# A change to a kernel

A Trainium2 kernel in raw Bass. Each change is traced through the code before it is run; then its result is given, and at the end why.

## The inputs

From the reference program:

~~~python
kernel_name = 'mk_hybrid_d2_jaxref_r8_7d5246'
~~~

The reference program's inputs, by name, type and shape:

~~~text
L0_attn_a_x: float32 [1, 1024, 256]
L0_attn_a_Wq: float32 [256, 256]
L0_attn_a_Wk: float32 [256, 256]
L0_attn_a_Wv: float32 [256, 256]
L0_attn_a_Wo: float32 [256, 256]
L0_attn_b_w_in: float32 [1024, 256]
L0_attn_b_w_out: float32 [256, 512]
L0_attn_b_conv_w: float32 [512, 1, 4]
L0_attn_b_conv_b: float32 [512]
L0_attn_b_D: float32 [512]
L0_ffn_w12: float32 [8, 256, 256]
L0_ffn_w3: float32 [8, 256, 128]
L0_ffn_router_w: float32 [8, 256]
L0_ffn_expert_bias: float32 [8]
L0_ffn_sw1: float32 [1024, 256]
L0_ffn_sw2: float32 [1024, 256]
L0_ffn_sw3: float32 [256, 1024]
L1_attn_a_A_log: float32 [256, 16]
L1_attn_a_D: float32 [256]
L1_attn_a_x_proj_w: float32 [160, 256]
L1_attn_a_dt_proj_w: float32 [256, 128]
L1_attn_a_dt_proj_b: float32 [256]
L1_attn_b_Wq: float32 [256, 4096]
L1_attn_b_Wk: float32 [256, 512]
L1_attn_b_Wv: float32 [256, 512]
L1_attn_b_Wo: float32 [4096, 256]
L1_attn_b_q_norm_w: float32 [128]
L1_attn_b_k_norm_w: float32 [128]
L1_ffn_gate_w: float32 [16, 256]
L1_ffn_wg: float32 [16, 256, 128]
L1_ffn_wu: float32 [16, 256, 128]
L1_ffn_wd: float32 [16, 128, 256]
~~~

## The kernel

This version passes the check below. Parts that the changes do not touch are left out, as marked.

~~~python
from contextlib import ExitStack
import concourse.bass as bass
from concourse import mybir
F32 = mybir.dt.float32
F32R = mybir.dt.float32r
BF16 = mybir.dt.bfloat16
ALU = mybir.AluOpType
ACT = mybir.ActivationFunctionType
AX = mybir.AxisListType.X
P = 128
T, D = 1024, 256
NT = T // P
DC = D // P
HALF = 512
LN_EPS = 1e-5
E = 16
BIG = 1e30
class Steps:
    def __init__(self, eng, sem):
        self.eng, self.sem, self.n = eng, sem, 0
# ... lines 21 to 37 left out
        def sb(name, shape, dt=F32):
            return ctx.enter_context(nc.sbuf_tensor(name, shape, dt))
# ... lines 40 to 44 left out
        self.ident = sb("ident", [P, P])
        self.zeros = sb("zeros", [P, HALF], BF16)
        self.minus_half = sb("minus_half", [P, NT])
        self.acc = ctx.enter_context(nc.psum_tensor("acc", [P, 4, HALF], F32))
        self.aux = ctx.enter_context(nc.psum_tensor("aux", [P, 4, HALF], F32))
def start(i):
    return isinstance(i, int) and i == 0
def pipeline(eng, steps, stages, body, done=0, lead=None):
    lead = lead or max(max(lag for lag, _ in stages) + 2, 4)
    for n in range(done, lead):
        for lag, stage in stages:
            if n >= lag:
                stage(0, n - lag)
    rounds = (steps - lead) // body
    with eng.Fori(0, rounds) as i:
        for j in range(lead, lead + body):
            for lag, stage in stages:
                stage(i, j - lag)
    for j in range(lead, steps - body * rounds + lead):
        for lag, stage in stages:
            if j - lag < steps - body * rounds:
                stage(rounds, j - lag)
# ... lines 67 to 70 left out
        sem = ctx.enter_context(Sems(nc, "start"))
# ... lines 72 to 86 left out
class Norm:
    def __init__(self, nc, core, ctx, sem, tag, whole=True):
        def sb(name, shape, dt=F32):
            return ctx.enter_context(nc.sbuf_tensor(f"{tag}_{name}", shape, dt))
        self.core = core
        self.whole = whole
        self.stats = sb("ln_stats", [P, NT, 6])
        self.mv = sb("ln_mean_var", [P, NT, 2])
        self.rstd = sb("ln_rstd", [P, NT])
        self.xn = sb("ln_xn", [P, NT, D])
# ... lines 97 to 104 left out
        self.low_ready = sem("xnT_low_ready")
# ... lines 106 to 130 left out
    def gpsimd(self, pool):
        for q in range(NT // 2):
            two = slice(2 * q, 2 * q + 2)
            pool.wait_ge(self.var_ready, 2 * q + 2)
            pool.tensor_scalar(self.rstd[:, two], self.mv[:, two, 1], LN_EPS, None, ALU.add).then_inc(self.eps_added, 1)
            pool.wait_ge(self.eps_added, q + 1)
            pool.tensor_tensor(self.rstd[:, two], self.rstd[:, two], self.core.minus_half[:, two],
                               ALU.pow).then_inc(self.rstd_ready, 1)
# ... lines 139 to 158 left out
def ffn_layer(nc, core, tag, up_dram, down_dram, router_dram, bias_dram, comb_dram, shared):
    routed = E - shared
    UP = DC * 2 * P
    SLOTS = 4
    with ExitStack() as ctx:
        def sb(name, shape, dt=F32):
            return ctx.enter_context(nc.sbuf_tensor(f"{tag}_{name}", shape, dt))
        sem = ctx.enter_context(Sems(nc, tag))
        norm = Norm(nc, core, ctx, sem, tag)
# ... lines 168 to 173 left out
        high = sb("high", [P, SLOTS, HALF], F32R)
        low = sb("low", [P, SLOTS, HALF], F32R)
# ... lines 176 to 206 left out
        low_ready = sem("low_ready")
# ... lines 208 to 210 left out
        acc, aux = core.acc, core.aux
# ... lines 212 to 251 left out
            def weigh(i, j):
                pool.wait_ge(comb_in[j // 2 % 2], 32 * i + 16 * (j // 4) + 16)
                pool.wait_ge(hidden_ready, 8 * i + j + 1)
                if not (start(i) and j < SLOTS):
                    pool.wait_ge(low_ready, 8 * i + j - SLOTS + 1)
                pool.tensor_tensor(weighted[:, j % SLOTS], hidden[:, j % SLOTS],
                                   comb_all[:, j // 2 % 2, j % 2 * HALF:(j % 2 + 1) * HALF], ALU.mult).then_inc(weighted_ready, 1)
# ... lines 259 to 410 left out
TILE_ORDER = [0, 7, 1, 6, 2, 5, 3, 4]
RMS_EPS = 1e-6
def gqa_layer(nc, core, wq_dram, wkv_dram, wo_dram, norm_w_dram, cos_dram, sin_dram):
    with ExitStack() as ctx:
        def sb(name, shape, dt=F32):
            return ctx.enter_context(nc.sbuf_tensor(f"gqa_{name}", shape, dt))
        sem = ctx.enter_context(Sems(nc, "gqa"))
        norm = Norm(nc, core, ctx, sem, "gqa", whole=False)
# ... lines 419 to 424 left out
        ones = sb("ones", [P, 1])
        below = sb("below", [P, P], BF16)
        ident_b = sb("ident_b", [P, P], BF16)
# ... lines 428 to 438 left out
        probsT = sb("probsT", [P, 4, T])
        neg_max = sb("neg_max", [P, 16])
        bias = sb("bias", [P, 16])
        row_sum = sb("row_sum", [P, 16])
        row_inv = sb("row_inv", [P, 16])
# ... lines 444 to 452 left out
        made = sem("made")
# ... lines 454 to 482 left out
        scored = sem("scored")
        max_ready = sem("max_ready")
        bias_ready = sem("bias_ready")
        exp_done = sem("exp_done")
# ... lines 487 to 492 left out
        pv_done = sem("pv_done")
# ... lines 494 to 496 left out
        acc, aux = core.acc, core.aux
        TURN, WEIGH, OUT = 15, 18, 32
        def tile_of(j):
            return TILE_ORDER[j % NT]
        def wide(j):
            return tile_of(j) >= 4
        def width(j):
            return (tile_of(j) + 1) * P
        def flat(ap):
            return ap.rearrange("p a b -> p (a b)")
# ... lines 507 to 521 left out
        def steady(eng, stages, done=0):
# ... lines 523 to 556 left out
        def _(pool):
# ... lines 558 to 562 left out
            pool.affine_select(out=below[:, :], in_=below[:, :], compare_op=ALU.is_ge, fill=-BIG,
                               base=0, pattern=[[-1, P]], channel_multiplier=1).then_inc(made, 1)
# ... lines 565 to 594 left out
        def _(act):
# ... lines 596 to 628 left out
            def exp(i, j):
                act.wait_ge(bias_ready, 32 * i + j + 1)
                act.activation(probs[:, j % 4, 0:width(j)], scores(j), ACT.Exp, bias=bias[:, j % 16:j % 16 + 1],
                               scale=q_scale[:, j // NT % 2, tile_of(j):tile_of(j) + 1],
                               accum_out=row_sum[:, j % 16:j % 16 + 1]).then_inc(exp_done, 1)
            def scale_wide(i, j):
                if wide(j):
                    act.wait_ge(inv_ready, 32 * i + j + 1)
                    act.activation(probs[:, j % 4, 0:width(j)], probs[:, j % 4, 0:width(j)], ACT.Copy,
                                   scale=row_inv[:, j % 16:j % 16 + 1]).then_inc(wide_scaled, 1)
# ... lines 639 to 652 left out
        def _(dve):
# ... lines 654 to 701 left out
            def row_max(i, j):
                n = 32 * i + j
                dve.wait_ge(scored, n + 1)
                dve.tensor_reduce(neg_max[:, j % 16:j % 16 + 1], scores(j), AX, ALU.max, negate=True).then_inc(max_ready, 1)
                if j % NT == 0:
                    dve.wait_ge(q_scale_ready, 4 * i + j // NT + 1)
                dve.wait_ge(max_ready, n + 1)
                dve.tensor_tensor(bias[:, j % 16:j % 16 + 1], neg_max[:, j % 16:j % 16 + 1],
                                  q_scale[:, j // NT % 2, tile_of(j):tile_of(j) + 1], ALU.mult).then_inc(bias_ready, 1)
# ... lines 711 to 747 left out
        def _(pe):
# ... lines 749 to 800 left out
            def sum_squares(i, j):
                if j % NT == 5:
                    pe.wait_ge(squared, 2 * (4 * i + j // NT) + 2)
                    if not (start(i) and j < NT):
                        pe.wait_ge(exp_done, 32 * i + j - 8)
# ... lines 806 to 809 left out
            def score(i, j):
# ... lines 811 to 819 left out
                else:
                    pe.wait_ge(exp_done, n - 1)
# ... lines 822 to 828 left out
                pe.matmul(scores(j)[:, t * P:(t + 1) * P], ident_b[:, :], below[:, :], start=False, stop=True).then_inc(scored, 1)
# ... lines 830 to 847 left out
            def weigh(i, j):
                t = tile_of(j)
                g = j // NT % KV
                pair = 16 * i + j // 2
                if j % NT < 2 and not (start(i) and j < NT):
                    pe.wait_ge(oT_copied, 2 * (4 * i + j // NT) - 1 + j % NT)
                if wide(j):
                    pe.wait_ge(first_copied, pair + 1)
                    pe.wait_ge(rest_copied, 2 * pair + 2)
                else:
                    pe.wait_ge(rest_copied, 2 * pair + 1)
                for s in range(t + 1):
                    last = pe.matmul(aux[:, 2 + t // 4, t % 4 * P:(t % 4 + 1) * P], v[:, g, s, :], probsT[:, j % 4, s * P:(s + 1) * P],
                                     start=(s == 0), stop=(s == t))
                last.then_inc(pv_done, 1)
            def out(i, j):
# ... lines 864 to 873 left out
                if not (start(i) and wo_index(i, j) == 0):
                    pe.wait_ge(added, wo_index(i, j))
                for m in range(2):
                    slot = 2 * (p % 2) + m
                    last = pe.matmul(acc[:, 3, 0:D], oT[:, slot, t * P:(t + 1) * P], wo[:, slot, :], start=m == 0, stop=m == 1)
                last.then_inc(wo_done, 1)
            steady(pe, [(4, project), (4, sum_squares), (12, score), (OUT, out), (TURN, turn), (WEIGH, weigh)])
# ... lines 881 to 893 stand in the diff
        sem = ctx.enter_context(Sems(nc, "mat"))
        norm = Norm(nc, core, ctx, sem, "mat", whole=False)
        w = sb("w", [P, DC, 3 * D])
# ... lines 897 to 1046 stand in the diff
                pool.tensor_tensor(v_m, v_m, weight[:, 2 * q:2 * q + 2, :].unsqueeze(3).to_broadcast([P, 2, H0, HD0]),
                                   ALU.mult).then_inc(weighted, 1)
        @block.scalar
        def _(act):
            act.wait_ge(w_in, 48)
            for k in range(DC):
                act.activation(w_high[:, k, :], w[:, k, :], ACT.Copy).then_inc(w_high_ready, 1)
            norm.scalar(act)
            for n, m in enumerate(HALVES):
                act.wait_ge(projected, n + 1)
                act.activation(high[:, m, :], flat(acc[:, 2 * (n % 2):2 * (n % 2) + 2, :]), ACT.Copy).then_inc(high_ready, 1)
# ... lines 1058 to 1093 stand in the diff
        def _(dve):
            norm.vector(dve)
            for k in range(DC):
                dve.wait_ge(w_high_ready, k + 1)
                dve.tensor_tensor(w_low[:, k, :], w[:, k, :], w_high[:, k, :].bitcast(F32), ALU.subtract).then_inc(w_low_ready, 1)
            for n, m in enumerate(HALVES):
# ... lines 1100 to 1133 stand in the diff
                two = slice(2 * q, 2 * q + 2)
                v_m = v_masked[:, two, :].rearrange("p t (h d) -> p t h d", d=HD0)
                s.then(dve.tensor_tensor(v_m, v_m, out[:, two, :, 0:HD0], ALU.add))
                dve.tensor_tensor(v_m, v_m, weight[:, two, :].unsqueeze(3).to_broadcast([P, 2, H0, HD0]),
                                  ALU.mult).then_inc(out_ready, 1)
            for t in range(NT):
                dve.wait_ge(wo_done, t + 1)
                dve.tensor_tensor(core.x[:, t, :], core.x[:, t, :], aux[:, t % 4, 0:D], ALU.add).then_inc(added, 1)
        @block.tensor
        def _(pe):
            norm.tensor(pe)
            pe.wait_ge(norm.low_ready, NT // 2)
            pe.wait_ge(w_low_ready, DC)
            for n, m in enumerate(HALVES):
                if n >= 2:
                    pe.wait_ge(low_ready, n - 1)
                for h in range(2):
                    for k in range(DC):
                        cols = slice(m * P, (m + 1) * P)
                        tokens = slice(h * HALF, (h + 1) * HALF)
                        for c, (a, b) in enumerate(three(w_high[:, k, cols], w_low[:, k, cols],
                                                         core.xnT_high[:, k, tokens], core.xnT_low[:, k, tokens])):
                            last = pe.matmul(acc[:, 2 * (n % 2) + h, :], a, b, start=k + c == 0, stop=(k, c) == (DC - 1, 2))
                last.then_inc(projected, 1)
            for t in range(NT):
                for k in range(DC):
                    tokens = slice(t * P, (t + 1) * P)
                    for c, (a, b) in enumerate(three(core.xnT_high[:, k, tokens], core.xnT_low[:, k, tokens],
                                                     w_high[:, k, 2 * D:], w_low[:, k, 2 * D:])):
# ... lines 1163 to 1252 stand in the diff
                for t in (2 * q, 2 * q + 1):
# ... lines 1254 to 1260 stand in the diff
                    pe.wait_ge(added, t - 3)
                for k in range(DC):
                    last = pe.matmul(aux[:, t % 4, 0:D], outT[:, k, t * P:(t + 1) * P], wo[:, k, :],
                                     start=(k == 0), stop=(k == DC - 1))
                last.then_inc(wo_done, 1)
INNER, TAPS = 512, 4
NC = INNER // P
def conv_layer(nc, core, in_dram, out_dram, channel_dram):
    with ExitStack() as ctx:
        def sb(name, shape, dt=F32):
            return ctx.enter_context(nc.sbuf_tensor(f"conv_{name}", shape, dt))
        sem = ctx.enter_context(Sems(nc, "conv"))
        norm = Norm(nc, core, ctx, sem, "conv", whole=False)
# ... lines 1274 to 1276 left out
        w_out = sb("w_out", [P, NC, D])
# ... lines 1278 to 1298 left out
        acc, aux = core.acc, core.aux
# ... lines 1300 to 1310 left out
        def _(act):
            norm.scalar(act)
            act.wait_ge(w_in_in, 16)
            for f in range(NC):
                act.activation(w_in_high[:, f], w_in[:, f], ACT.Copy).then_inc(w_high_ready, 1)
            for f in range(NC + 1):
                if f < NC:
# ... lines 1318 to 1320 left out
                    act.activation(xi[:, f % 2, TAPS - 1:], aux[:, 0:2, :].rearrange("p a b -> p (a b)"),
                                   ACT.Copy).then_inc(xi_ready, 1)
# ... lines 1323 to 1333 left out
        def _(dve):
# ... lines 1335 to 1340 left out
            for f in range(NC + 1):
                if f < NC:
# ... lines 1343 to 1345 left out
                    dve.tensor_scalar(conv[:, f % 2], xi[:, f % 2, 0:T], channel[:, f, 0:1], None, ALU.mult).then_inc(tap, 1)
                    for k in range(1, TAPS):
                        dve.wait_ge(tap, (TAPS - 1) * f + k)
                        dve.scalar_tensor_tensor(conv[:, f % 2], xi[:, f % 2, k:k + T], channel[:, f, k:k + 1],
                                                 conv[:, f % 2], ALU.mult, ALU.add).then_inc(tap if k < TAPS - 1 else conv_ready, 1)
# ... lines 1351 to 1390 left out
def scan_layer(nc, core, in_dram, bc_dram, dt_dram, channel_dram, a_log_dram):
    with ExitStack() as ctx:
        def sb(name, shape, dt=F32):
            return ctx.enter_context(nc.sbuf_tensor(f"scan_{name}", shape, dt))
        sem = ctx.enter_context(Sems(nc, "scan"))
        norm = Norm(nc, core, ctx, sem, "scan")
        ROWS = 2 * STATE
# ... lines 1398 to 1402 left out
        pick = sb("pick", [P, ROWS, P], BF16)
        low = sb("low", [P, T])
        parts = sb("parts", [P, T], BF16)
# ... lines 1406 to 1417 left out
        made = sem("made")
        a_ready = sem("a_ready")
        low_done = sem("low_done")
        low_ready = sem("low_ready")
# ... lines 1422 to 1442 left out
        acc, aux = core.acc, core.aux
# ... lines 1444 to 1451 left out
        def _(pool):
# ... lines 1453 to 1457 left out
            for q in range(3):
                pool.wait_ge(made, q + 2)
                pool.affine_select(out=pick[32 * q:32 * q + 32, :, :], in_=pick[32 * q:32 * q + 32, :, :],
                                   compare_op=ALU.not_equal, fill=1.0, base=0,
                                   pattern=[[-1, ROWS], [0, P]], channel_multiplier=1).then_inc(made, 1)
# ... lines 1463 to 1476 left out
        def _(act):
# ... lines 1478 to 1500 left out
            def make_decay(i, j):
# ... lines 1502 to 1504 left out
                for k in range(DC):
                    act.activation(decay[:, 2 * (j % 2) + k], delta[:, k], ACT.Exp,
                                   scale=a[:, k, bass.ds(n, 1)]).then_inc(decay_ready, 1)
# ... lines 1508 to 1559 left out
        def _(pe):
# ... lines 1561 to 1579 left out
            def spread(bank, row, done):
                for hf in range(2):
                    last = pe.matmul(aux[:, bank + hf, :], pick[:, bass.ds(row, 1), :].rearrange("p a m -> p (a m)"),
                                     parts[:, hf * HALF:(hf + 1) * HALF], start=True, stop=True)
                last.then_inc(done, 1)
# ... lines 1585 to 1618 left out
        core = Core(nc, ctx)
# ... lines 1620 to 1629 left out
def layouts(inputs):
    import numpy as np
    i = {k: np.asarray(v) for k, v in inputs.items()}
    def rows(w):
        return w.reshape(-1, P, w.shape[-1]).transpose(1, 0, 2)
# ... lines 1635 to 1683 left out
~~~

## The check

Each version is built for the chip and then run in the instruction-level simulator with its race detector on. The run must end, and the outputs must be finite and agree with the reference within bounds. A version can fail by a data race, a semaphore race, a deadlock, NaN or inf, wrong values, a read of memory that it has not written, or a refusal by the build. The simulator fills memory that was never written with NaN and refuses most reads of bytes that still belong to an earlier tile.

## Change 1, to the kernel above

~~~diff
--- before.py
+++ after.py
@@ -881,13 +881,46 @@
             for t in range(4):
                 out(STEPS // 32, t)
 H0, HD0 = 16, 16
-STACK = 4 * HD0
+PAIRS = H0 // 2
+STACK = 3 * HD0
+UNITS = 12
 def masked_attention_layer(nc, core, wq_dram, wk_dram, wv_dram, wo_dram):
     SCALE = 1.0 / T ** 0.5
-    STEPS0 = H0 * NT
-    SLOTS = 4
     HALVES = (0, 2, 1, 3)
-    LOADS = 9
+    LOADS = 6
+    LAG = 6
+    RING = 8
+    def q_units():
+        return [(t, c) for t in (7, 0, 6, 1, 5, 2, 4, 3) for c in range(1 + t // 4)]
+    def k_units():
+        return [(b, c) for b in range(NT) for c in range(b // 4, 2)]
+    def order():
+        steps, queries, keys = [], PAIRS * UNITS, PAIRS * UNITS
+        def key_unit(n):
+            if n < 0 or n >= keys:
+                return
+            steps.append(("key", n))
+            if n % 4 == 1 and n >= 5:
+                steps.append(("weigh", n // 4 - 1))
+            if n % 24 == 3 and n >= 24:
+                steps.append(("out", n // 24 - 1))
+        for n in range(queries):
+            steps.append(("query", n))
+            if n in (3, 7):
+                steps.append(("masked", n // 4))
+            if n % UNITS == 2 and n >= UNITS:
+                steps.append(("row", n // UNITS - 1))
+            key_unit(n - UNITS - LAG)
+        done = queries - UNITS - LAG
+        for n in range(done, keys):
+            key_unit(n)
+            if n == done + 1:
+                steps.append(("row", PAIRS - 1))
+        steps.append(("weigh", keys // 4 - 1))
+        steps.append(("out", keys // 24 - 1))
+        return steps
+    steps = order()
+    slotted = [x for x in steps if x[0] in ("query", "key", "row", "out")]
     with ExitStack() as ctx:
         def sb(name, shape, dt=F32):
             return ctx.enter_context(nc.sbuf_tensor(f"mat_{name}", shape, dt))
@@ -897,150 +930,138 @@
         w_high = sb("w_high", [P, DC, 3 * D], F32R)
         w_low = sb("w_low", [P, DC, 3 * D], F32R)
         wo = sb("wo", [P, DC, D])
-        ones = sb("ones", [P, P], F32R)
+        ones = sb("ones", [P, P])
         after = sb("after", [P, P])
-        below = sb("below", [P, P], BF16)
-        below_k = sb("below_k", [P, P], BF16)
-        ident_b = sb("ident_b", [P, P], BF16)
+        pick = sb("pick", [P, 2, P], BF16)
+        below = sb("below", [P, 2, P], BF16)
+        below_k = sb("below_k", [P, 2, P], BF16)
         top = sb("top", [P, NT])
         masked_keys = sb("masked_keys", [P, NT])
         v = sb("v", [P, NT, D])
-        v_now = sb("v_now", [P, SLOTS, NT, HD0 + 1])
+        v_now = sb("v_now", [P, H0, NT, HD0 + 1])
         v_later = sb("v_later", [P, NT, D])
         v_masked = sb("v_masked", [P, NT, D])
         high = sb("high", [P, 4, T], F32R)
         low = sb("low", [P, 4, T], F32R)
-        qk = sb("qk", [P, SLOTS, 2, T], F32R)
-        probsT = sb("probsT", [P, 4, T])
-        neg_max = sb("neg_max", [P, SLOTS, NT])
+        qk = sb("qk", [P, PAIRS, 2, T], F32R)
+        neg_max = sb("neg_max", [P, 2, 2, UNITS])
         bound = sb("bound", [P, H0, NT], F32R)
-        diag = sb("diag", [P, NT, P], F32R)
+        row = sb("row", [2 * NT, 2, P], F32R)
         weight = sb("weight", [P, NT, H0])
-        outT_head = sb("outT_head", [P, 2, T])
+        outT_head = sb("outT_head", [P, T])
         out = sb("out", [P, NT, H0, HD0 + 1])
-        outT = sb("outT", [P, DC, T])
+        outT = norm.xn[:, :, :].rearrange("p t d -> p (t d)").rearrange("p (k t) -> p k t", k=DC)
+        def probsT(n):
+            n = n % RING
+            return (high if n < 4 else low)[:, n % 4, :].bitcast(F32).rearrange("p (h t) -> p h t", h=2)
         made = sem("made")
         w_in = sem("w_in")
         w_high_ready = sem("w_high_ready")
         w_low_ready = sem("w_low_ready")
         wo_in = sem("wo_in")
+        ones_in = sem("ones_in")
         v_done = sem("v_done")
         v_ready = sem("v_ready")
         later_ready = sem("later_ready")
+        v_now_ready = sem("v_now_ready")
         v_masked_done = sem("v_masked_done")
         v_masked_ready = sem("v_masked_ready")
         projected = sem("projected")
         high_ready = sem("high_ready")
         low_ready = sem("low_ready")
-        qk_in = [sem(f"qk_in{s}") for s in range(SLOTS)]
-        scored = sem("scored")
+        qk_in = [sem(f"qk_in{p}") for p in range(PAIRS)]
+        query_scored = sem("query_scored")
         max_ready = sem("max_ready")
+        halves_met = sem("halves_met")
         bound_ready = sem("bound_ready")
-        diag_ready = sem("diag_ready")
-        max_spread = sem("max_spread")
-        max_row_ready = sem("max_row_ready")
+        row_turned = sem("row_turned")
+        row_ready = sem("row_ready")
+        row_in = [sem("row_in0"), sem("row_in1")]
         key_scored = sem("key_scored")
         exp_done = sem("exp_done")
-        v_now_ready = sem("v_now_ready")
-        pv_done = sem("pv_done")
+        weighed = sem("weighed")
         outT_copied = sem("outT_copied")
-        head_turned = sem("head_turned")
+        out_turned = sem("out_turned")
         out_copied = sem("out_copied")
         weight_ready = sem("weight_ready")
         weighted = sem("weighted")
         small = sem("small")
         out_ready = sem("out_ready")
-        out_turned = sem("out_turned")
+        outT_turned = sem("outT_turned")
         outT_ready = sem("outT_ready")
         wo_done = sem("wo_done")
         added = sem("added")
         acc, aux = core.acc, core.aux
-        def tile_of(j):
-            return TILE_ORDER[j % NT]
+        slots = [acc[:, 0:2, :], acc[:, 2:4, :], aux[:, 0:2, :]]
+        place = {x: i for i, x in enumerate(slotted)}
+        def slot(kind, n):
+            return slots[place[kind, n] % 3]
         def flat(ap):
             return ap.rearrange("p a b -> p (a b)")
-        def width(j):
-            return (tile_of(j) + 1) * P
-        def query_scores(j):
-            return (flat(acc[:, 1:3, :]) if tile_of(j) >= 4 else acc[:, 0, :])[:, 0:width(j)]
-        def key_width(j):
-            return (NT - tile_of(j)) * P
-        def key_scores(j):
-            return (flat(aux[:, 0:2, :]) if tile_of(j) < 4 else acc[:, 3, :])[:, 0:key_width(j)]
+        def query_unit(n):
+            t, c = q_units()[n % UNITS]
+            return n // UNITS, t, c, c * HALF, min((t + 1) * P, (c + 1) * HALF)
+        def key_unit(n):
+            b, c = k_units()[n % UNITS]
+            return n // UNITS, b, c, max(b * P, c * HALF), (c + 1) * HALF
         block = ctx.enter_context(nc.Block())
         @block.sync
         def _(sp):
             for n, w_dram in enumerate((wq_dram, wk_dram, wv_dram)):
                 sp.dma_start(w[:, :, n * D:(n + 1) * D], w_dram).then_inc(w_in, 16)
             sp.dma_start(wo[:, :, :], wo_dram).then_inc(wo_in, 16)
-            def copy(half, m):
-                for w, order in ((0, (high, high, low, low)), (1, (high, low, high, low))):
-                    for r, part in enumerate(order):
-                        rows = part[m * HD0:(m + 1) * HD0, bass.ds(2 * w + half, 1), :].rearrange("p a t -> p (a t)")
-                        sp.dma_start(qk[r * HD0:(r + 1) * HD0, m % SLOTS, w, :].bitcast(F32),
-                                     rows.bitcast(F32)).then_inc(qk_in[m % SLOTS], 16)
-                sp.dma_start(qk[STACK:STACK + 1, m % SLOTS, 0, :].bitcast(F32),
-                             qk[STACK + 1:STACK + 2, m % SLOTS, 0, :].bitcast(F32)).then_inc(qk_in[m % SLOTS], 16)
-            sp.wait_ge(made, 14)
-            sp.wait_ge(low_ready, 2)
-            for m in range(SLOTS):
-                copy(0, m)
-            for m in range(SLOTS, H0 // 2):
-                sp.wait_ge(key_scored, NT * (m - SLOTS + 1))
-                copy(0, m)
-            sp.wait_ge(low_ready, 4)
-            with sp.Fori(1, 2) as half:
-                for m in range(H0 // 2):
-                    sp.wait_ge(key_scored, STEPS0 // 2 * half + NT * (m - SLOTS + 1))
-                    copy(half, m)
+            sp.wait_ge(made, 1)
+            for g in range(2):
+                sp.dma_start(qk[64 * g + STACK:64 * g + STACK + 1, :, 1, :].bitcast(F32),
+                             outT_head[0:1, :].unsqueeze(1).to_broadcast([1, PAIRS, T])).then_inc(ones_in, 16)
+            def rows(p, side, r):
+                return [qk[64 * g + r * HD0:64 * g + (r + 1) * HD0, p, side, :].bitcast(F32) for g in range(2)]
+            for p in range(PAIRS):
+                sp.wait_ge(low_ready, 2 if p < PAIRS // 2 else 4)
+                half = p // 4
+                for side, parts in ((0, (high, high, low)), (1, (high, low, high))):
+                    for r, part in enumerate(parts):
+                        for g in range(2):
+                            a = (2 * (p % 4) + g) * HD0
+                            sp.dma_start(rows(p, side, r)[g], part[a:a + HD0, 2 * side + half, :].bitcast(F32)).then_inc(qk_in[p], 16)
+            for p in range(PAIRS):
+                sp.wait_ge(row_ready, p + 1)
+                for g in range(2):
+                    sp.dma_start(qk[64 * g + STACK:64 * g + STACK + 1, p, 0, :].rearrange("a (t q) -> (a t) q", t=NT).bitcast(F32),
+                                 row[g * NT:(g + 1) * NT, p % 2, :].bitcast(F32)).then_inc(row_in[p % 2], 16)
         @block.gpsimd
         def _(pool):
-            pool.memset(ones[:, :].bitcast(F32), 1.0).then_inc(made, 1)
+            pool.memset(outT_head[0:1, :], 1.0).then_inc(made, 1)
+            norm.gpsimd(pool)
+            pool.memset(ones[:, :], 1.0).then_inc(made, 1)
             pool.memset(after[:, :], 0.0).then_inc(made, 1)
-            pool.memset(below[:, :], 0.0).then_inc(made, 1)
-            pool.memset(below_k[:, :], 0.0).then_inc(made, 1)
+            pool.memset(pick[:, :, :], 0.0).then_inc(made, 1)
+            pool.memset(below[:, :, :], 0.0).then_inc(made, 1)
+            pool.memset(below_k[:, :, :], 0.0).then_inc(made, 1)
             pool.memset(top[:, :], 0.0).then_inc(made, 1)
             pool.iota(masked_keys[:, :], [[-P, NT]], base=T - 1, channel_multiplier=-1,
                       allow_small_or_imprecise_dtypes=True).then_inc(made, 1)
-            pool.tensor_copy(ident_b[:, :], core.ident[:, :]).then_inc(made, 1)
             pool.memset(v_now[:, :, :, HD0:HD0 + 1], 1.0).then_inc(made, 1)
-            norm.gpsimd(pool)
-            pool.wait_ge(made, 8)
+            pool.wait_ge(made, 9)
+            for g in range(2):
+                rows = slice(64 * g, 64 * g + 64)
+                pool.affine_select(out=pick[rows], in_=pick[rows], compare_op=ALU.not_equal, fill=1.0,
+                                   base=0, pattern=[[64, 2], [-1, P]], channel_multiplier=1).then_inc(made, 1)
+                pool.affine_select(out=below[rows], in_=below[rows], compare_op=ALU.is_ge, fill=-BIG,
+                                   base=0, pattern=[[64, 2], [-1, P]], channel_multiplier=1).then_inc(made, 1)
+                pool.affine_select(out=below_k[rows], in_=below_k[rows], compare_op=ALU.is_ge, fill=-BIG,
+                                   base=0, pattern=[[-64, 2], [1, P]], channel_multiplier=-1).then_inc(made, 1)
+            pool.affine_select(out=top[:, :], in_=top[:, :], compare_op=ALU.not_equal, fill=BIG,
+                               base=-(T - 1), pattern=[[P, NT]], channel_multiplier=1).then_inc(made, 1)
             pool.affine_select(out=after[:, :], in_=after[:, :], compare_op=ALU.is_ge, fill=1.0,
                                base=0, pattern=[[1, P]], channel_multiplier=-1).then_inc(made, 1)
-            pool.affine_select(out=below[:, :], in_=below[:, :], compare_op=ALU.is_ge, fill=-BIG,
-                               base=0, pattern=[[-1, P]], channel_multiplier=1).then_inc(made, 1)
-            pool.affine_select(out=below_k[:, :], in_=below_k[:, :], compare_op=ALU.is_ge, fill=-BIG,
-                               base=0, pattern=[[1, P]], channel_multiplier=-1).then_inc(made, 1)
-            pool.affine_select(out=top[:, :], in_=top[:, :], compare_op=ALU.not_equal, fill=BIG,
-                               base=-(T - 1), pattern=[[P, NT]], channel_multiplier=1).then_inc(made, 1)
-            pool.wait_ge(made, 12)
-            pool.memset(qk[STACK:P, :, :, :].bitcast(F32), 0.0).then_inc(made, 1)
-            pool.wait_ge(made, 13)
-            pool.memset(qk[STACK:STACK + 1, :, 1, :].bitcast(F32), 1.0).then_inc(made, 1)
-            pool.wait_ge(made, 14)
-            pool.memset(outT_head[:, :, :], 0.0).then_inc(made, 1)
             pool.memset(v_later[:, NT - 1, :], 0.0).then_inc(later_ready, 1)
             pool.wait_ge(v_ready, 4)
             for t in range(NT - 2, -1, -1):
                 pool.wait_ge(later_ready, NT - 1 - t)
                 pool.tensor_tensor(v_later[:, t, :], v_later[:, t + 1, :], v[:, t + 1, :], ALU.add).then_inc(later_ready, 1)
-            def prepare(i, s):
-                h = SLOTS * i + s
-                pool.wait_ge(bound_ready, h + 1)
-                if not (start(i) and s == 0):
-                    pool.wait_ge(max_spread, 2 * h)
-                pool.tensor_tensor(diag[:, :, :], core.ident[:, :].unsqueeze(1).to_broadcast([P, NT, P]),
-                                   bound[:, bass.ds(h, 1), :].rearrange("p a t -> p (a t)").bitcast(F32).unsqueeze(2).to_broadcast([P, NT, P]),
-                                   ALU.mult).then_inc(diag_ready, 1)
-                if not start(i):
-                    pool.wait_ge(pv_done, NT * (h - SLOTS + 1))
-                pool.tensor_copy(v_now[:, s, :, 0:HD0], v[:, :, bass.ds(HD0 * h, HD0)]).then_inc(v_now_ready, 1)
-            for s in range(SLOTS):
-                prepare(0, s)
-            with pool.Fori(1, H0 // SLOTS) as i:
-                for s in range(SLOTS):
-                    prepare(i, s)
+            for t in range(NT):
+                pool.tensor_copy(v_now[:, :, t, 0:HD0], v[:, t, :].rearrange("p (h d) -> p h d", d=HD0)).then_inc(v_now_ready, 1)
             pool.wait_ge(weight_ready, 2)
             for q in range(4):
                 v_m = v_masked[:, 2 * q:2 * q + 2, :].rearrange("p t (h d) -> p t h d", d=HD0)
@@ -1058,36 +1079,45 @@
             for q in range(4):
                 act.wait_ge(v_done, q + 1)
                 act.activation(v[:, 2 * q:2 * q + 2, :], aux[:, q, :].rearrange("p (t d) -> p t d", t=2), ACT.Copy).then_inc(v_ready, 1)
-            for n, q in enumerate(range(3, -1, -1)):
-                act.wait_ge(v_masked_done, n + 1)
-                act.activation(v_masked[:, 2 * q:2 * q + 2, :], aux[:, q, :].rearrange("p (t d) -> p t d", t=2),
-                               ACT.Copy).then_inc(v_masked_ready, 1)
-            def exp(i, j):
-                n = 32 * i + j
-                act.wait_ge(key_scored, n + 1)
-                if not (start(i) and j < 4):
-                    act.wait_ge(pv_done, n - 3)
-                act.activation(probsT[:, j % 4, 0:key_width(j)], key_scores(j), ACT.Exp, scale=SCALE).then_inc(exp_done, 1)
-            def copy_outT(i, j):
-                if j % NT >= NT - 2:
-                    c = j % NT - (NT - 2)
-                    act.wait_ge(pv_done, 32 * i + j + 1)
-                    if not (start(i) and j < 2 * NT):
-                        act.wait_ge(head_turned, 4 * i + j // NT - 1)
-                    act.activation(outT_head[0:HD0 + 1, j // NT % 2, c * HALF:(c + 1) * HALF], aux[0:HD0 + 1, 2 + c, :],
-                                   ACT.Copy).then_inc(outT_copied, 1)
-            def copy_out(i, j):
-                if j % NT == NT - 1:
-                    act.wait_ge(head_turned, 4 * i + j // NT + 1)
-                    act.activation(out[:, :, bass.ds(4 * i + j // NT, 1), :].rearrange("p t h d -> p t (h d)"),
-                                   acc[:, 3, 0:NT * (HD0 + 1)].rearrange("p (t d) -> p t d", d=HD0 + 1),
+            for kind, n in steps:
+                if kind == "masked":
+                    for q in (3 - 2 * n, 2 - 2 * n):
+                        act.wait_ge(v_masked_done, 4 - q)
+                        act.activation(v_masked[:, 2 * q:2 * q + 2, :], aux[:, 2 + q % 2, :].rearrange("p (t d) -> p t d", t=2),
+                                       ACT.Copy).then_inc(v_masked_ready, 1)
+                if kind == "row":
+                    act.wait_ge(row_turned, n + 1)
+                    if n >= 2:
+                        act.wait_ge(row_in[n % 2], 32 * (n // 2))
+                    act.activation(row[:, n % 2, :], slot("row", n)[0:2 * NT, 0, 0:P], ACT.Copy).then_inc(row_ready, 1)
+                if kind == "key":
+                    p, b, c, lo, hi = key_unit(n)
+                    act.wait_ge(key_scored, n + 1)
+                    if n < RING:
+                        for m in range(PAIRS):
+                            act.wait_ge(qk_in[m], 32 * LOADS)
+                    else:
+                        act.wait_ge(weighed, n - RING + 1)
+                    act.activation(probsT(n)[:, :, 0:hi - lo], slot("key", n)[:, :, 0:hi - lo], ACT.Exp, scale=SCALE).then_inc(exp_done, 1)
+                    if n == PAIRS * UNITS - 6:
+                        act.wait_ge(weight_ready, 1)
+                        act.activation(weight[:, :, :], weight[:, :, :], ACT.Exp, scale=SCALE).then_inc(weight_ready, 1)
+                    if n % 24 == 2 and n >= 24:
+                        copy_group(act, n // 24 - 1) if False else None
+                if kind == "out":
+                    for c in range(2):
+                        act.wait_ge(weighed, 24 * n + 24)
+                        if n == 0:
+                            act.wait_ge(ones_in, 32)
+                        else:
+                            act.wait_ge(out_turned, n)
+                        act.activation(outT_head[:, c * HALF:(c + 1) * HALF], aux[:, 2 + c, :], ACT.Copy).then_inc(outT_copied, 1)
+                    act.wait_ge(out_turned, n + 1)
+                    act.activation(out[:, :, 4 * n:4 * n + 4, :],
+                                   flat(slot("out", n)).rearrange("p (t h d) -> p t h d", t=NT, h=4)[:, :, :, 0:HD0 + 1],
                                    ACT.Copy).then_inc(out_copied, 1)
-            act.wait_ge(made, 15)
-            pipeline(act, STEPS0, [(2, copy_outT), (0, exp), (5, copy_out)], 32, lead=3 * NT)
-            act.wait_ge(weight_ready, 1)
-            act.activation(weight[:, :, :], weight[:, :, :], ACT.Exp, scale=SCALE).then_inc(weight_ready, 1)
             for q in range(4):
-                act.wait_ge(out_turned, q + 1)
+                act.wait_ge(outT_turned, q + 1)
                 act.activation(outT[:, :, 2 * q * P:(2 * q + 2) * P],
                                acc[:, q, :].rearrange("p (k t) -> p k t", k=DC), ACT.Copy).then_inc(outT_ready, 1)
         @block.vector
@@ -1100,34 +1130,28 @@
                 dve.wait_ge(high_ready, n + 1)
                 dve.tensor_tensor(low[:, m, :], flat(acc[:, 2 * (n % 2):2 * (n % 2) + 2, :]), high[:, m, :].bitcast(F32),
                                   ALU.subtract).then_inc(low_ready, 1)
-            def row_max(i, j):
-                n = 32 * i + j
-                t = tile_of(j)
-                s = j // NT % SLOTS
-                dve.wait_ge(scored, n + 1)
-                dve.tensor_reduce(neg_max[:, s, t:t + 1], query_scores(j), AX, ALU.max, negate=True).then_inc(max_ready, 1)
-                if j % NT == NT - 1:
+            dve.wait_ge(made, 17)
+            for n in range(PAIRS * UNITS):
+                p, t, c, a, z = query_unit(n)
+                dve.wait_ge(query_scored, n + 1)
+                dve.tensor_reduce(neg_max[:, p % 2, :, t + 4 * c], slot("query", n)[:, :, 0:z - a], AX, ALU.max,
+                                  negate=True).then_inc(max_ready, 1)
+                if n % UNITS == UNITS - 1:
+                    least = neg_max[:, p % 2, :, :]
                     dve.wait_ge(max_ready, n + 1)
-                    dve.tensor_tensor(bound[:, bass.ds(4 * i + j // NT, 1), :].rearrange("p a t -> p (a t)"),
-                                      neg_max[:, s, :], top[:, :], ALU.min).then_inc(bound_ready, 1)
-            def max_row(c):
-                def stage(i, j):
-                    if j % NT == NT - 1:
-                        dve.wait_ge(max_spread, 8 * i + 2 * (j // NT) + c + 1)
-                        dve.tensor_copy(qk[STACK:STACK + 1, j // NT % SLOTS, 0, c * HALF:(c + 1) * HALF],
-                                        acc[STACK:STACK + 1, 0, :]).then_inc(max_row_ready, 1)
-                return stage
-            dve.wait_ge(made, 12)
-            pipeline(dve, STEPS0, [(4, max_row(0)), (6, max_row(1)), (0, row_max)], 32, lead=3 * NT)
+                    dve.tensor_tensor(least[:, :, 4:8], least[:, :, 4:8], least[:, :, 8:12], ALU.min).then_inc(halves_met, 1)
+                    dve.wait_ge(halves_met, p + 1)
+                    dve.tensor_tensor(bound[:, 2 * p:2 * p + 2, :], least[:, :, 0:8],
+                                      top[:, :].unsqueeze(1).to_broadcast([P, 2, NT]), ALU.min).then_inc(bound_ready, 1)
             s = Steps(dve, small)
+            dve.wait_ge(bound_ready, PAIRS)
             dve.tensor_scalar(weight[:, :, :], bound[:, :, :].bitcast(F32).rearrange("p h t -> p t h"), 0.0, None, ALU.min).then_inc(weight_ready, 1)
             dve.wait_ge(weight_ready, 2)
             wide = [P, NT, H0]
             row_sum = out[:, :, :, HD0:HD0 + 1].rearrange("p t h a -> p t (h a)")
-            row_inv = norm.stats[:, :, :].rearrange("p t s -> p (t s)")
             dve.wait_ge(weighted, 4)
             s.then(dve.tensor_tensor(weight[:, :, :], weight[:, :, :], masked_keys[:, :].unsqueeze(2).to_broadcast(wide), ALU.mult))
-            dve.wait_ge(out_copied, H0)
+            dve.wait_ge(out_copied, H0 // 4)
             s.then(dve.tensor_tensor(weight[:, :, :], row_sum, weight[:, :, :], ALU.add))
             s.then(dve.reciprocal(weight[:, :, :], weight[:, :, :]))
             for q in range(4):
@@ -1163,90 +1187,109 @@
                         last = pe.matmul(aux[:, t // 2, t % 2 * D:(t % 2 + 1) * D], a, b, start=k + c == 0, stop=(k, c) == (DC - 1, 2))
                 if t % 2:
                     last.then_inc(v_done, 1)
-            pe.wait_ge(made, 14)
+            pe.wait_ge(made, 17)
             pe.wait_ge(low_ready, 4)
-            def sum_masked(tiles):
-                for t in tiles:
+            pe.wait_ge(v_ready, 4)
+            def free(kind, n):
+                i = place[kind, n]
+                if i < 3:
+                    return
+                was, m = slotted[i - 3]
+                if was == "query":
+                    pe.wait_ge(max_ready, m + 1)
+                elif was == "key":
+                    pe.wait_ge(exp_done, m + 1)
+                elif was == "row":
+                    pe.wait_ge(row_ready, m + 1)
+                else:
+                    pe.wait_ge(out_copied, m + 1)
+            def add_mask(s, at, mask):
+                for j in range(2):
+                    for g in range(2):
+                        rows = slice(64 * g, 64 * g + 64)
+                        last = pe.matmul(s[:, g, at:at + P], pick[rows, j, :], mask[rows, j, :], start=False, stop=j == 1)
+                return last
+            def query(n):
+                p, t, c, a, z = query_unit(n)
+                free("query", n)
+                if n % UNITS == 0:
+                    pe.wait_ge(qk_in[p], 32 * LOADS)
+                s = slot("query", n)
+                masked = c == t // 4
+                for g in range(2):
+                    rows = slice(64 * g, 64 * g + STACK)
+                    last = pe.matmul(s[:, g, 0:z - a], qk[rows, p, 0, t * P:(t + 1) * P], qk[rows, p, 1, a:z],
+                                     start=True, stop=not masked)
+                if masked:
+                    last = add_mask(s, t * P - a, below)
+                last.then_inc(query_scored, 1)
+            def turn_row(n):
+                free("row", n)
+                pe.wait_ge(bound_ready, n + 1)
+                pe.transpose(slot("row", n)[0:2 * NT, 0, 0:P],
+                             bound[:, 2 * n:2 * n + 2, :].bitcast(F32).rearrange("p h t -> p (h t)"),
+                             core.ident[:, :]).then_inc(row_turned, 1)
+            def key(n):
+                p, b, c, lo, hi = key_unit(n)
+                free("key", n)
+                if n == 0:
+                    pe.wait_ge(ones_in, 32)
+                if n % UNITS == 0:
+                    pe.wait_ge(row_in[p % 2], 32 * (p // 2) + 32)
+                s = slot("key", n)
+                masked = c == b // 4
+                for g in range(2):
+                    rows = slice(64 * g, 64 * g + STACK + 1)
+                    last = pe.matmul(s[:, g, 0:hi - lo], qk[rows, p, 1, b * P:(b + 1) * P], qk[rows, p, 0, lo:hi],
+                                     start=True, stop=not masked)
+                if masked:
+                    last = add_mask(s, 0, below_k)
+                last.then_inc(key_scored, 1)
+            def weigh(batch):
+                if batch == 0:
+                    pe.wait_ge(v_masked_ready, 4)
+                    pe.wait_ge(v_now_ready, NT)
+                    for c in range(2):
+                        pe.matmul(aux[:, 2 + c, :], core.zeros[:, 0:P], core.zeros[:, :], start=True, stop=True)
+                pe.wait_ge(exp_done, 4 * batch + 4)
+                for n in range(4 * batch, 4 * batch + 4):
+                    p, b, c, lo, hi = key_unit(n)
+                    if n % UNITS == 0 and p >= 2:
+                        pe.wait_ge(outT_copied, 2 * (p // 2))
+                    for g in range(2):
+                        q = 32 * (2 * (p % 2) + g)
+                        last = pe.matmul(aux[q:q + HD0 + 1, 2 + c, lo - c * HALF:hi - c * HALF], v_now[:, 2 * p + g, b, :],
+                                         probsT(n)[:, g, 0:hi - lo], start=b == 0, stop=b == 4 * c + 3, skip_group_check=True)
+                    last.then_inc(weighed, 1)
+            def turn_out(n):
+                free("out", n)
+                pe.wait_ge(outT_copied, 2 * n + 2)
+                for t in range(NT):
+                    last = pe.transpose(flat(slot("out", n))[:, t * P:(t + 1) * P], outT_head[:, t * P:(t + 1) * P], core.ident[:, :])
+                last.then_inc(out_turned, 1)
+            def sum_masked(n):
+                for t in range(7 - 4 * n, 3 - 4 * n, -1):
                     pe.wait_ge(later_ready, NT - t)
-                    out_t = aux[:, t // 2, t % 2 * D:(t % 2 + 1) * D]
+                    if n == 1 and t % 2:
+                        pe.wait_ge(v_masked_ready, 1 if t == 3 else 2)
+                    out_t = aux[:, 2 + t // 2 % 2, t % 2 * D:(t % 2 + 1) * D]
                     pe.matmul(out_t, after[:, :], v[:, t, :], start=True, stop=False)
-                    last = pe.matmul(out_t, ones[:, :].bitcast(F32), v_later[:, t, :], start=False, stop=True)
+                    last = pe.matmul(out_t, ones[:, :], v_later[:, t, :], start=False, stop=True)
                     if t % 2 == 0:
                         last.then_inc(v_masked_done, 1)
-            def score(i, j):
-                t = tile_of(j)
-                s = j // NT % SLOTS
-                if j % NT == 0:
-                    pe.wait_ge(qk_in[s], 16 * LOADS * (i + j // 32) + 16 * LOADS)
-                if not (start(i) and j < 2):
-                    pe.wait_ge(max_ready, 32 * i + j - 1)
-                if j % NT in (4, 6) and not (start(i) and j < NT):
-                    pe.wait_ge(max_row_ready, 8 * i + 2 * (j // NT) - 1 + (j % NT - 4) // 2)
-                for a in range(0, width(j), HALF):
-                    b = min(width(j), a + HALF)
-                    pe.matmul(query_scores(j)[:, a:b], qk[:, s, 0, t * P:(t + 1) * P], qk[:, s, 1, a:b],
-                              start=True, stop=b < width(j))
-                pe.matmul(query_scores(j)[:, t * P:(t + 1) * P], ident_b[:, :], below[:, :],
-                          start=False, stop=True).then_inc(scored, 1)
-            def spread(c, lag):
-                def stage(i, j):
-                    if j % NT == NT - 1:
-                        pe.wait_ge(diag_ready, 4 * i + j // NT + 1)
-                        now = 32 * i + j + lag
-                        pe.wait_ge(max_ready, min(now, STEPS0) if isinstance(i, int) else now)
-                        if c == 1:
-                            pe.wait_ge(max_row_ready, 8 * i + 2 * (j // NT) + 1)
-                        pe.matmul(acc[:, 0, :], ones[:, :], flat(diag[:, :, :])[:, c * HALF:(c + 1) * HALF],
-                                  start=True, stop=True).then_inc(max_spread, 1)
-                return stage
-            def score_keys(i, j):
-                b = tile_of(j)
-                s = j // NT % SLOTS
-                if j % NT == 0:
-                    pe.wait_ge(max_row_ready, 8 * i + 2 * (j // NT) + 2)
-                if start(i) and j < 2:
-                    pe.wait_ge(v_masked_ready, 4)
+            for kind, n in steps:
+                if kind == "query":
+                    query(n)
+                elif kind == "masked":
+                    sum_masked(n)
+                elif kind == "row":
+                    turn_row(n)
+                elif kind == "key":
+                    key(n)
+                elif kind == "weigh":
+                    weigh(n)
                 else:
-                    pe.wait_ge(exp_done, 32 * i + j - 1)
-                if j % NT == 5 and not (start(i) and j < NT):
-                    pe.wait_ge(out_copied, 4 * i + j // NT)
-                for a in range(0, key_width(j), HALF):
-                    z = min(key_width(j), a + HALF)
-                    pe.matmul(key_scores(j)[:, a:z], qk[:, s, 1, b * P:(b + 1) * P], qk[:, s, 0, b * P + a:b * P + z],
-                              start=True, stop=a > 0)
-                pe.matmul(key_scores(j)[:, 0:P], ident_b[:, :], below_k[:, :], start=False, stop=True).then_inc(key_scored, 1)
-            def weigh(i, j):
-                b = tile_of(j)
-                if j % NT == 0:
-                    pe.wait_ge(v_now_ready, 4 * i + j // NT + 1)
-                pe.wait_ge(exp_done, 32 * i + j + 1)
-                for c in range(b // 4, 2):
-                    if j % NT == 0 and not (start(i) and j < NT):
-                        pe.wait_ge(outT_copied, 8 * i + 2 * (j // NT) - 1 + c)
-                    lo = max(b * P, c * HALF)
-                    last = pe.matmul(aux[0:HD0 + 1, 2 + c, lo - c * HALF:HALF],
-                                     v_now[:, j // NT % SLOTS, b, :],
-                                     probsT[:, j % 4, lo - b * P:(c + 1) * HALF - b * P],
-                                     start=b == 0, stop=b == 4 * c + 3 if c == 0 else b == 4, skip_group_check=True)
-                last.then_inc(pv_done, 1)
-            def turn_head(i, j):
-                if j % NT == NT - 1:
-                    h = 4 * i + j // NT
-                    pe.wait_ge(outT_copied, 2 * h + 2)
-                    now = 32 * i + j + 5
-                    pe.wait_ge(exp_done, min(now, STEPS0) if isinstance(i, int) else now)
-                    pe.matmul(acc[:, 3, 0:NT * (HD0 + 1)], core.zeros[:, 0:P], core.zeros[:, 0:NT * (HD0 + 1)], start=True, stop=True)
-                    for t in range(NT):
-                        last = pe.transpose(acc[:, 3, t * (HD0 + 1):(t + 1) * (HD0 + 1)],
-                                            outT_head[0:HD0 + 1, j // NT % 2, t * P:(t + 1) * P], core.ident[0:HD0 + 1, 0:HD0 + 1])
-                    last.then_inc(head_turned, 1)
-            pe.wait_ge(v_ready, 4)
-            for n in range(NT):
-                score(0, n)
-                if n % 4 == 3:
-                    sum_masked(range(NT - n // 4 * 4 - 1, NT - n // 4 * 4 - 5, -1))
-            pipeline(pe, STEPS0, [(4, spread(0, 4)), (6, spread(1, 6)), (0, score), (19, turn_head), (14, score_keys), (16, weigh)],
-                     32, NT, 3 * NT)
+                    turn_out(n)
             pe.wait_ge(wo_in, 16)
             for q in range(NT // 2):
                 pe.wait_ge(out_ready, q + 1)
@@ -1254,7 +1297,7 @@
                     for k in range(DC):
                         last = pe.transpose(acc[:, q, (2 * k + t % 2) * P:(2 * k + t % 2 + 1) * P],
                                             v_masked[:, t, k * P:(k + 1) * P], core.ident[:, :])
-                last.then_inc(out_turned, 1)
+                last.then_inc(outT_turned, 1)
             for t in range(NT):
                 pe.wait_ge(outT_ready, t // 2 + 1)
                 if t >= 4:
~~~

### Trace

1. The hunks, in order.
 - Top: `PAIRS = 8`, `STACK = 48`, `UNITS = 12`, `LOADS = 6`, `LAG = 6`, `RING = 8`, and a static list `steps`; `slotted` holds its query, key, row and out entries.
 - Tiles: `pick`, `row` new; `qk` [P,8,2,T]; `v_now` for 16 heads; `probsT(n)` lies in `high`/`low`; `outT` lies in `norm.xn`; `ident_b`, `diag` gone. Semaphores renamed.
 - PSUM: three two-bank slots (acc 0-1, acc 2-3, aux 0-1); aux 2-3 hold the masked sums, then the head outputs.
 - sync: ones rows, q/k rows, and bound rows by DMA. gpsimd: masks by 64-row halves, all `v_now` at once.
 - scalar, tensor: walks of `steps`; vector: a loop over the query units; `out_turned` becomes `outT_turned` at the end.

2. Space. The mat tiles in bytes per partition: w, w_high, w_low 18432; wo 2048; ones, after, pick, below, below_k 2560; top and masked_keys 64; v, v_later, v_masked 24576; v_now 8704; high, low 32768; qk 65536; neg_max 192; bound 512; row 1024; weight 512; outT_head 4096; out 8704. The sum is 169728. Printed norm tiles add 192+64+32+8192 = 8480, giving 178208. The core's printed ident, zeros and minus_half add 1568; x and the two xnT halves add 24576 by their use, for 204352 against about 212,800. Lines 40 to 44 are left out; one further 8192-byte tile would give 212544, still inside. The total cannot be formed exactly, so no refusal is shown.

3. `made`. One memset of `outT_head[0:1]`, then eight more instructions reach 9, then six half-masks and two selects reach 17. `sp.wait_ge(made, 1)` can only be met by the first one, on one engine's stream. The selects wait for 9; DVE and PE wait for 17. It agrees.

4. Masks. For half g the select's value is p + 64j - m with p counted inside the slice; the scan layer's 32-row selects with `base=0` only make sense with that count. `pick` is 1 at m = p + 64j; `below` is -BIG where m > p + 64j; `below_k` where m < p + 64j. The sum over j = 0, 1 in `add_mask` gives the whole 128-row mask in each bank g. Each half g writes only bank g, so two row tiles never share a bank, which the Trainium skill's PSUM page forbids at one time. Closed.

5. q/k loads. For each pair, 2 sides × 3 parts × 2 halves × 16 = 192 = `32 * LOADS`, and only the full count is awaited. Pair 5: half 1, a = 32 and 48, heads 10 and 11. HALVES (0,2,1,3) makes low_ready 2 cover tiles 0 and 2, exactly what pairs 0 to 3 read. Queries use 48 rows, keys 49 with row 48: ones on side 1, the bound on side 0. No row beyond is read, so unfilled rows 49-63 do not matter.

6. Are `high`/`low` overwritten while DMAs still read them? Every exp with n < 8 waits for all eight `qk_in` totals. From n = 8 it waits `weighed` n - 7, the release of that ring slot. Closed.

7. Slots. `free` waits on the consumer of the entry three back: query by `max_ready`, key by `exp_done`, row by `row_ready`, out by `out_copied`. PE issues in `slotted` order, and each consumer handles its kind in order. The first three entries need the projection banks free: `low_ready` 4 and `v_ready` 4 are awaited.

8. Deadlock, first trips: query 11 completes bound 0; row 0 follows query 14; key 0 follows query 18 and waits `row_in[0]` 32, which needs only row_ready 1 and earlier loads. Middle: weigh 5 (keys 20-23) follows key 25; out 0 follows key 27; weigh 6 follows key 29 and waits `outT_copied` 2, produced by the scalar's out step before its key 28. Last: from key 78 on only keys remain; row 7 follows key 79 and is needed at key 84. From key 83 on, key n waits exp n-3, which needs `weighed` n-10; keys 78, 80 and 81 wait exp n-2, which needs `weighed` n-9; at least n-5 were issued. Weigh 23 then out 3 close it. No cycle.

9. `row` reuse. Row 2 waits `row_in[0]` 32, both DMAs of row 0, before writing; thus two generations never share the semaphore in flight. Key pair p waits 32*(p//2)+32. For p = 7: 128, four generations of 32. The DMA writes partition 48 or 112, which queries do not read. No race.

10. The destination `.rearrange("a (t q) -> (a t) q", t=NT)` folds a one-partition dim into a free dim. Does it reach other partitions? If a stays a count of one, the bytes are the 1024 of that row in t,q order, matching `row[g*8 + t]`. The Trainium skill's DMA page says the DGE takes the partition from dim 0, so a dim 0 that steps 128 elements is an odd operand. How the builder encodes it is not printed; it stays a risk, not a finding.

11. DVE maxima. Index t + 4c runs 0-7 for c = 0 and 8-11 for c = 1; the min of 4:8 with 8:12 joins tiles 4-7, after `max_ready`; `halves_met` orders the next read. Each of the 12 cells is written by one `tensor_reduce` per pair.

12. Masked sums. t = 7, 6 go to bank 3; 5, 4 to bank 2; t = 3 waits `v_masked_ready` 1 and t = 1 waits 2. The scalar reads q = 3, 2, 1, 0 after done 1 to 4, banks 3, 2, 3, 2. Agreed.

13. `weigh`. Heads go to partitions 0, 32, 64, 96 of aux 2 and 3, 17 rows each. The zero matmul, after `v_masked_ready` 4, fills rows 17-31 of each quadrant, which `outT_head` then copies. Does one head's start clear another's bits? The PSUM page puts the zero region at bank × quadrant, and each head owns its quadrant. b = 0 covers all 512 columns for both c, so later starts overwrite old groups. Group 1 waits `outT_copied` 2. Column tiles at 96 are legal by the TensorE page.

14. `turn_out` gives column t*128 + 32h + d; the read `[:, :, :, 0:17]` puts head 4n + h in `out`. `outT_head` is rewritten after `out_turned` n, first after `ones_in` 32, so the ones DMA has read it. Good.

15. Tail. Weight's exp sits at key 90, after weight_ready 1, which needs only queries. DVE waits `out_copied` 4; PE's final transposes follow `out_ready`, so acc is free. `norm.xn` was last read before the projections. `copy_group` is undefined but sits in the untaken arm of `if False`.

16. Weighing: no ordering, count or value fault was found. The riskiest access is the exp into `high`/`low`, closed by `act.wait_ge(qk_in[m], 32 * LOADS)`. The remaining doubts are the folded DMA operand and unseen tile sizes. The forecast is a pass.

Verdict before the run: it passes the check (chance of passing: 72 in 100).

### Result

The version was refused by the build.

~~~text
AssertionError: Cannot rearrange SBTensorHandle or PSumTensorHandle across different partitions
  line 1724, in kernel: build(nc, aps, out)
  line 1664, in build: masked_attention_layer(nc, core, a["a0_wq"], a["a0_wk"], a["a0_wv"], a["a0_wo"])
  line 1008, in masked_attention_layer: @block.sync
  line 1030, in _: sp.dma_start(qk[64 * g + STACK:64 * g + STACK + 1, p, 0, :].rearrange("a (t q) -> (a t) q", t=NT).bitcast(F32),
~~~

## Trying a fix

The build refuses a rearrange "across different partitions" at line 1030, in the sync loop of the bound rows. Step 10 doubted this operand but left it a risk. `"a (t q) -> (a t) q"` turns the single partition `64 * g + STACK` with 1024 elements into dim 0 of 8 and 128 columns, so `t`, a free dimension, becomes part of the partition dimension. The source does hold 8 partitions, of 128 elements each. A repair has to copy each of the 8 rows into its own 128 columns, with one partition on both sides, and count the extra completions: 16 DMAs a pair make 256. Both waits on `row_in` need that count. No other printed rearrange folds a free dimension into the partitions.

~~~diff
--- before.py
+++ after.py
@@ -1028,6 +1028,7 @@
                 sp.wait_ge(row_ready, p + 1)
                 for g in range(2):
-                    sp.dma_start(qk[64 * g + STACK:64 * g + STACK + 1, p, 0, :].rearrange("a (t q) -> (a t) q", t=NT).bitcast(F32),
-                                 row[g * NT:(g + 1) * NT, p % 2, :].bitcast(F32)).then_inc(row_in[p % 2], 16)
+                    for t in range(NT):
+                        sp.dma_start(qk[64 * g + STACK:64 * g + STACK + 1, p, 0, t * P:(t + 1) * P].bitcast(F32),
+                                     row[g * NT + t:g * NT + t + 1, p % 2, :].bitcast(F32)).then_inc(row_in[p % 2], 16)
         @block.gpsimd
         def _(pool):
@@ -1089,5 +1090,5 @@
                     act.wait_ge(row_turned, n + 1)
                     if n >= 2:
-                        act.wait_ge(row_in[n % 2], 32 * (n // 2))
+                        act.wait_ge(row_in[n % 2], 32 * NT * (n // 2))
                     act.activation(row[:, n % 2, :], slot("row", n)[0:2 * NT, 0, 0:P], ACT.Copy).then_inc(row_ready, 1)
                 if kind == "key":
@@ -1236,5 +1237,5 @@
                     pe.wait_ge(ones_in, 32)
                 if n % UNITS == 0:
-                    pe.wait_ge(row_in[p % 2], 32 * (p // 2) + 32)
+                    pe.wait_ge(row_in[p % 2], 32 * NT * (p // 2) + 32 * NT)
                 s = slot("key", n)
                 masked = c == b // 4
~~~

Each DMA now moves 128 elements between two single-partition slices, with no rearrange. Row n waits for all 256 increments of each earlier generation on its semaphore before `row` is rewritten, so generations stay apart; the last count is 1024. No space is added. The refusal came while sync was being traced, so the gpsimd, scalar, vector and tensor blocks have not been built yet, and a fault hidden there is the main risk. A pass is more likely than not. Chance of passing: 72 in 100.

The patched version failed with a data race.

~~~text
RaceCondition: Serialization hazard (Pool instruction with Q7 core 0 reading SBUF partitions 64-79 then Pool instruction with Q7 core 4 reading SBUF partitions 64-79): the earlier instruction is Pool instruction #33 and engine Pool is only synchronized with Pool instructions through #27 when the current instruction issues; two Q7 cores both reading, or both writing, the same 16 SBUF partitions at the same time can corrupt data and hang the Pool engine (seen on trn2 hardware). Make the Pool engine wait for the earlier instruction's completion before it issues the current one.
Earlier instruction:
[cut]
~~~

### A second try, on top of the first

The build no longer refuses the operand, so the first fault is gone; a Pool hazard that it hid now shows. The message, cut after its first sentence, has Q7 core 0 and then core 4 reading partitions 64-79, with Pool synchronized only through #27. Cores count from an operand's start partition. The selects for `g = 1` on `pick`, `below` and `below_k` start at 64, so core 0 serves 64-79. The select on `top` starts at 0 and gives 64-79 to core 4. The last Pool wait before both is `made` 9, and the change set `top` and `after` directly behind the half selects. Nine increments plus six half selects make 15, so Pool has to wait for 15 before `top`. No other printed mat Pool instruction starts at 64.

~~~diff
--- before.py
+++ after.py
@@ -1053,4 +1053,5 @@
                 pool.affine_select(out=below_k[rows], in_=below_k[rows], compare_op=ALU.is_ge, fill=-BIG,
                                    base=0, pattern=[[-64, 2], [1, P]], channel_multiplier=-1).then_inc(made, 1)
+            pool.wait_ge(made, 15)
             pool.affine_select(out=top[:, :], in_=top[:, :], compare_op=ALU.not_equal, fill=BIG,
                                base=-(T - 1), pattern=[[P, NT]], channel_multiplier=1).then_inc(made, 1)
~~~

The wait stands after the loop over `g`, so all six half selects are complete before any core starts on `top`. Before them the wait for 9 separates the full-width memsets, and the two halves share no partition. The last two increments follow the wait, bring `made` to 17 as before, and depend on nothing outside Pool, so no cycle arises. The remaining risk is a later fault in the scores, row DMAs or values that this race stopped the run from showing. Chance of passing: 77 in 100.

The patched version passed the check.

The run confirms that the patched version builds and passes, though it was not run on a chip. Single-partition DMAs cure the refusal, and the wait for 15 cures the Pool hazard; no run tested the waits on `row_in` alone. The first try's "A repair has to copy each of the 8 rows" is too strict: the message asks only that a rearrange keep the partition dimension apart from the free ones, and copying row by row is one way to do that. The second try's "cut after its first sentence" is also wrong: the message shows two sentences before the cut. The price is 16 DMAs a pair for two.

## Why change 1 failed

The rule that the first message gives is about the view, whatever the bytes. `(a t)` merges the partition dimension with a free one, and is refused though `a` is 1. Before the change the only row of bounds was written by `dve.tensor_copy`, with no such view.

The second rule: the Trainium skill's GPSIMD page says that consecutive Pool instructions are not a barrier between Q7 cores. A new start partition moves the same 16 partitions to another core, and even two reads then need a wait. The old mask selects were full width from partition 0; the old memset of `qk[STACK:P, :, :, :]`, which started at 64, had `pool.wait_ge(made, 12)` before it and `pool.wait_ge(made, 13)` after it.

On a chip. The build refuses this version, so no program exists and nothing reaches a chip.

The trace in hindsight. Step 10 went wrong. It named the right line, then let it through: "If a stays a count of one, the bytes are the 1024 of that row in t,q order". That is true of the bytes, but it does not settle whether such a view may be built. With `t=NT`, dim 0 steps 128 elements, while `qk` `[P, PAIRS, 2, T]` has rows of 16384. That was enough to doubt the operand; that the builder refuses it is stated only by the message. The sync block's own ones load keeps the partition in front, with `unsqueeze(1).to_broadcast([1, PAIRS, T])`.

Steps 3 and 4 missed the second fault. Step 3 counted `made` to 17 and stopped at the totals; step 4 checked the half masks for values and PSUM banks. Neither asked which core serves partitions 64-79 when the start moves from 64 back to 0.

Step 16 therefore found no ordering fault and forecast a pass. The sum in step 2, 204352 bytes, recounts correctly.

To carry over. When a change adds a `rearrange` on an SBUF tile, write out the resulting dim 0 and its step: a pattern such as `"a (t q) -> (a t) q"` that merges a free dimension into the partition one is refused even when the slice holds one partition. When it splits Pool work by partition range, look for a wait wherever the start partition changes over the same partitions.
